# Second-norm transposes taken off the tensor engine: 32x32 vector transposes plus scalar-engine quadrant moves through reused buffers, for all blocks but the last

A Trainium2 kernel in raw Bass, reviewed for correctness before it was run.

## The reference

~~~python
import numpy as np
import jax
import jax.numpy as jnp
def _softmax(x, axis=-1):
    return jax.nn.softmax(x, axis=axis)
def _gelu(x):
    return jax.nn.gelu(x, approximate=True)
def _silu(x):
    return jax.nn.silu(x)
def _sigmoid(x):
    return jax.nn.sigmoid(x)
def _layernorm(x, axis=-1, eps=1e-05):
    m = jnp.mean(x, axis=axis, keepdims=True)
    v = jnp.var(x, axis=axis, keepdims=True)
    return (x - m) / jnp.sqrt(v + eps)
def _scatter_add(tgt, idx, src, axis=0):
    return tgt.at[idx].add(src)
def _segment_sum(src, seg, n):
    return jax.ops.segment_sum(src, seg, n)
kernel_name = 'mk_seq_preln_d1_jaxref_r4_28f100'
def setup_inputs(seed: int=0):
    np.random.seed(seed)
    _w = jnp.asarray
    def _L0_attn_setup():
        import jax, jax.numpy as jnp
        import numpy as np
        D = 512
        EPS = 1e-05
        def _hgrn_scan(a, b):
            def comb(c1, c2):
                a1, b1 = c1
                a2, b2 = c2
                return (a1 * a2, b1 * a2 + b2)
            _, h = jax.lax.associative_scan(comb, (a, b), axis=1)
            return h
        key = jax.random.key(seed)
        ks = jax.random.split(key, 6)
        B, T = (4, 1024)
        gain = 2 ** (-2.5)
        scale = gain * np.sqrt(6.0 / (D + D))
        def w(k):
            return jax.random.uniform(k, (D, D), jnp.float32, -scale, scale)
        return {'hidden_states': jax.random.normal(ks[0], (B, T, D), jnp.float32), 'Wi': w(ks[1]), 'Wf': w(ks[2]), 'Wg': w(ks[3]), 'Wo': w(ks[4]), 'g_norm_weight': jnp.ones((D,), jnp.float32)}
    _L0_attn_in = _L0_attn_setup()
    def _L0_ffn_setup():
        import jax, jax.numpy as jnp
        import numpy as np
        B_, S_, H_, O_ = (4, 512, 512, 512)
        E_, R_ = (8, 16)
        LORA_ALPHA = 16.0
        key = jax.random.key(seed)
        ks = jax.random.split(key, 5)
        x = jax.random.normal(ks[0], (B_, S_, H_), dtype=jnp.float32)
        W = jax.random.normal(ks[1], (O_, H_), dtype=jnp.float32) * 0.02
        gate_w = jax.random.normal(ks[2], (E_, H_), dtype=jnp.float32) * 0.02
        A = jax.random.normal(ks[3], (E_, R_, H_), dtype=jnp.float32) * 0.02
        B = jax.random.normal(ks[4], (E_, O_, R_), dtype=jnp.float32) * 0.02
        return {'x': x, 'W': W, 'gate_w': gate_w, 'A': A, 'B': B}
    _L0_ffn_in = _L0_ffn_setup()
    _d = {'L0_attn_hidden_states': _L0_attn_in['hidden_states'], 'L0_attn_Wi': _L0_attn_in['Wi'], 'L0_attn_Wf': _L0_attn_in['Wf'], 'L0_attn_Wg': _L0_attn_in['Wg'], 'L0_attn_Wo': _L0_attn_in['Wo'], 'L0_attn_g_norm_weight': _L0_attn_in['g_norm_weight'], 'L0_ffn_W': _L0_ffn_in['W'], 'L0_ffn_gate_w': _L0_ffn_in['gate_w'], 'L0_ffn_A': _L0_ffn_in['A'], 'L0_ffn_B': _L0_ffn_in['B']}
    _x0 = _d['L0_attn_hidden_states']
    _d['L0_attn_hidden_states'] = jax.random.normal(jax.random.fold_in(jax.random.key(seed), 1), (2, 2048, 512), dtype=_x0.dtype)
    del _x0
    return _d
def reference(L0_attn_hidden_states, L0_attn_Wi, L0_attn_Wf, L0_attn_Wg, L0_attn_Wo, L0_attn_g_norm_weight, L0_ffn_W, L0_ffn_gate_w, L0_ffn_A, L0_ffn_B):
    def _L0_attn_ref(hidden_states, Wi, Wf, Wg, Wo, g_norm_weight):
        import jax, jax.numpy as jnp
        import numpy as np
        D = 512
        EPS = 1e-05
        def _hgrn_scan(a, b):
            def comb(c1, c2):
                a1, b1 = c1
                a2, b2 = c2
                return (a1 * a2, b1 * a2 + b2)
            _, h = jax.lax.associative_scan(comb, (a, b), axis=1)
            return h
        x = hidden_states
        i_raw = jnp.einsum('btd,de->bte', x, Wi)
        f_raw = jnp.einsum('btd,de->bte', x, Wf)
        i = jax.nn.silu(i_raw) * jax.nn.sigmoid(-f_raw)
        a = jnp.exp(jax.nn.log_sigmoid(f_raw))
        o = _hgrn_scan(a, i)
        g = jnp.einsum('btd,de->bte', x, Wg)
        rms = o * jax.lax.rsqrt(jnp.mean(o * o, axis=-1, keepdims=True) + EPS)
        o = rms * g_norm_weight * (g * jax.nn.sigmoid(g))
        return jnp.einsum('btd,de->bte', o, Wo)
    def _L0_ffn_ref(x, W, gate_w, A, B):
        import jax, jax.numpy as jnp
        import numpy as np
        B_, S_, H_, O_ = (4, 512, 512, 512)
        E_, R_ = (8, 16)
        LORA_ALPHA = 16.0
        bsz, seq, hid = x.shape
        E = gate_w.shape[0]
        x_flat = x.reshape(-1, hid)
        out = x_flat @ W.T
        logits = x_flat @ gate_w.T
        probs = jax.nn.softmax(logits, axis=-1)
        topk_w, topk_idx = jax.lax.top_k(probs, 2)
        topk_w = topk_w / jnp.sum(topk_w, axis=-1, keepdims=True)
        onehot = jax.nn.one_hot(topk_idx, E, dtype=x.dtype)
        wmat = jnp.einsum('tk,tke->te', topk_w, onehot) * LORA_ALPHA
        h = jnp.einsum('th,erh->etr', x_flat, A)
        hw = h * wmat.T[:, :, None]
        lora = jnp.einsum('etr,eor->to', hw, B)
        return (out + lora).reshape(bsz, seq, -1)
    x = L0_attn_hidden_states
    x = x + _L0_attn_ref(_layernorm(x, axis=-1), L0_attn_Wi, L0_attn_Wf, L0_attn_Wg, L0_attn_Wo, L0_attn_g_norm_weight)
    x = x + _L0_ffn_ref(_layernorm(x, axis=-1), L0_ffn_W, L0_ffn_gate_w, L0_ffn_A, L0_ffn_B)
    return x
_drawn_inputs = setup_inputs
def setup_inputs(seed=0):
    import zlib
    import numpy as np
    out = dict(_drawn_inputs(seed))
    spreads = {'L0_attn_g_norm_weight': (1.0, 0.6)}
    factors = {'L0_attn_Wf': 4.79}
    for name, (base, spread) in spreads.items():
        noise = np.random.default_rng([zlib.crc32(name.encode()), seed]).standard_normal(out[name].shape)
        drawn = base * np.exp(spread * noise) if base else spread * noise
        out[name] = jnp.asarray(drawn.astype(out[name].dtype))
    for name, factor in factors.items():
        out[name] = (out[name] * factor).astype(out[name].dtype)
    return out
~~~

## The kernel before

This version passed the check below.

Parts that the change does not touch are left out, as marked.

~~~python
from collections import namedtuple
from contextlib import ExitStack
import concourse.bass as bass
from concourse import mybir
Block = namedtuple("Block", "j par tb")
def hgrn_lora_moe(nc, x_in, xT_in, gn_in, wproj_in, wo_in, wffn_in, wb_in, out):
    F32, F32R, U32 = mybir.dt.float32, mybir.dt.float32r, mybir.dt.uint32
    ALU, ACT = mybir.AluOpType, mybir.ActivationFunctionType
    P = 128
    NSEQ, SEQ, D = x_in.shape
    NT = 4
    TOK = NT * P
    NBLK = NSEQ * SEQ // TOK
    NK = D // P
    ER = wb_in.shape[0]
    FW = wffn_in.shape[2]
    E = FW - D - ER
    R = ER // E
    HALF = FW // 2
    REST = D - HALF
    EPS, ALPHA = 1e-5, 16.0
    PROJ = 3 * NK * P
    QF, QI, QG = range(3)
    SQ = 32
    NSQ = P // SQ
    x_v = x_in.rearrange("b (t n p) d -> b t p n d", n=NT, p=P)
    xT_v = xT_in.rearrange("b (k p) (t m) -> b t p k m", p=P, m=TOK)
    stats_row = nc.dram_tensor("stats_row", [2 * NT, P], F32).ap()
    out_v = out.rearrange("b (t n p) d -> b t n p d", n=NT, p=P)
    ctx = ExitStack()
    with ctx:
        def sb(name, shape, dt=F32):
            return ctx.enter_context(nc.sbuf_tensor(name, shape, dt))
        def pb(name):
            return ctx.enter_context(nc.psum_tensor(name, [P, 512], F32))
        def sem(name):
            return ctx.enter_context(nc.semaphore(name))
# ... lines 38 to 46 left out
        x = [sb(f"x_seq{i}", [P, NT, D]) for i in range(2)]
        x1 = sb("x1", [P, NT, D])
        xn = sb("xn", [P, NT, D])
        outb = sb("outb", [P, 2, D])
        xT = sb("xT", [P, NK, TOK])
        stats_bc = sb("stats_bc", [P, NT, 2, P])
        xnT_h = sb("xnT_h", [P, NK, TOK], F32R)
        xnT_l = sb("xnT_l", [P, NK, TOK], F32R)
        x2T_h = sb("x2T_h", [P, NK, TOK], F32R)
# ... lines 56 to 73 left out
        hw = sb("hw", [P, NT, ER])
        hwT_h = sb("hwT_h", [ER, TOK], F32R)
        hwT_l = sb("hwT_l", [ER, TOK], F32R)
        bn1, ve1 = sb("bn1", [P, NT, 6]), sb("ve1", [P, NT])
        stats1, stats1T = sb("stats1", [P, SQ]), sb("stats1T", [P, SQ])
        mv1 = stats1[:, 0:2 * NT].rearrange("p (n s) -> p n s", s=2)
        bn2, mv2, ve2, rstd2 = (sb(n, s) for n, s in (("bn2", [P, NT, 6]), ("mv2", [P, NT, 2]), ("ve2", [P, NT]), ("rstd2", [P, NT])))
        ms, rr = sb("ms", [P, NT]), sb("rr", [P, NT])
        ident = sb("ident", [P, P])
# ... lines 83 to 88 left out
        def main_e1(n):
            return tp[0] if n == 3 else main[n]
        def main_e2(n):
            return main[(NT + n) % 3]
        def main_c(n):
            return main[(2 * NT + n) % 3]
        def first(b, j):
            return isinstance(b.j, int) and b.j == j
        def wo_bank(b, n):
            return tp[0] if first(b, 0) and n == NT - 1 else main_c(n)
        T1_FIRST = [tp[1], tp[0], main[0], main[1]]
        def tile_of(featT, n):
            return featT[:, :, n * P:(n + 1) * P]
        def by_chunk(psum):
            return psum[:, :].rearrange("p (k t) -> p k t", t=P)
        s_x = [sem("x_seq0_loaded"), sem("x_seq1_loaded")]
        s_xt = [sem(f"x_tile{n}_loaded") for n in range(NT)]
        s_gn = sem("gn_loaded")
        s_xT = sem("xT_loaded")
        s_row, s_bc = sem("stats_row_stored"), sem("stats_broadcast")
        s_out = [sem("out0_stored"), sem("out1_stored")]
        s_const = sem("constants_made")
        s_ident, s_quads = sem("ident_zeroed"), sem("quads_made")
# ... lines 112 to 114 left out
        s_proj = [sem("f_done"), sem("i_done"), sem("g_done")]
        s_t1, s_t2, s_hwt = sem("t1_done"), sem("t2_done"), sem("hwt_done")
        s_e1, s_e2, s_rms, s_c = sem("e1_done"), sem("e2_done"), sem("rms_done"), sem("c_done")
        s_decay, s_inject, s_value, s_gate = sem("decay_ready"), sem("inject_ready"), sem("value_ready"), sem("gate_ready")
        s_sq, s_oghi = sem("osq_ready"), sem("og_hi")
        s_t1hi, s_t2hi, s_hwhi = sem("t1_hi"), sem("t2_hi"), sem("hw_hi")
        s_h, s_topw = sem("h_copied"), sem("topw_ready")
        s_u, s_v, s_scan, s_carry = sem("silu_i"), sem("scan_input"), sem("scan_done"), sem("carry_saved")
        s_w, s_og, s_oglo, s_osum = sem("silu_g"), sem("og_ready"), sem("og_lo"), sem("osum_ready")
        s_oT, s_part = sem("osum_transposed"), sem("osq_part_ready")
        s_t1lo, s_t2lo, s_hwlo = sem("t1_lo"), sem("t2_lo"), sem("hw_lo")
        s_x1w, s_top, s_topi, s_gap = sem("x1_rest"), sem("top_ready"), sem("topi_ready"), sem("gap_ready")
        s_eq, s_pick, s_wmat, s_hw = sem("eq_ready"), sem("pick_ready"), sem("wmat_ready"), sem("hw_ready")
        s_ob, s_ms, s_x1 = sem("out_ready"), sem("ms_ready"), sem("x1_ready")
        s_bn1, s_mv1, s_ve1, s_xn1 = sem("bn1_done"), sem("mv1_done"), sem("ve1_ready"), sem("xn1_ready")
        s_st0, s_stT = sem("stats1_zeroed"), sem("stats_transposed")
        s_cen, s_xnT = sem("xT_centred"), sem("xnT_ready")
        s_bn2, s_mv2, s_ve2, s_xn2 = sem("bn2_done"), sem("mv2_done"), sem("ve2_ready"), sem("xn2_ready")
        s_zero = sem("carry_zeroed")
        s_rstd1, s_rr, s_rstd2 = sem("rstd1_ready"), sem("rr_ready"), sem("rstd2_ready")
        def flow(eng, step):
            step(None, Block(0, 0, 0), Block(1, 1, 0))
            with eng.Fori(0, (NBLK - 2) // 2) as k:
                step(Block(2 * k, 0, k), Block(2 * k + 1, 1, k), Block(2 * k + 2, 0, k + 1))
                step(Block(2 * k + 1, 1, k), Block(2 * k + 2, 0, k + 1), Block(2 * k + 3, 1, k + 1))
            step(Block(NBLK - 2, 0, NBLK // 2 - 1), Block(NBLK - 1, 1, NBLK // 2 - 1), None)
        LAST = Block(NBLK - 1, 1, NBLK // 2 - 1)
        def out_tile(b, n):
            return x1[:, n, :] if b is LAST else outb[:, n % 2, :]
        AREAS = [ap[:, :, :].rearrange("p n d -> p (n d)") for ap in (x1, x[1], xT, outb, xn)]
        GROUPS = []
        def flat(ap):
            return ap.rearrange("p k n -> p (k n)")
        def group(area, src, hi, lo, at=0):
            GROUPS.append((src, AREAS[area][:, at:at + src.shape[1]], hi, lo, area))
        QW = NK * P
        for q in range(3):
# ... lines 152 to 161 left out
        AFTER = {G3: 2, G_WO: G3}
        s_stage = [sem(f"weights{g}_loaded") for g in range(len(GROUPS))]
        BY_POOL = (0, G_FFN0, G_WO, G_FFN1, G_B)
        block = ctx.enter_context(nc.Block())
        @block.sync
        def _(sp):
# ... lines 168 to 171 left out
            def broadcast_stats(b):
                sp.wait_ge(s_stT, b.j)
                for q in range(NSQ):
                    sp.dma_start(stats_row[:, q * SQ:(q + 1) * SQ], stats1T[q * SQ:q * SQ + 2 * NT, :]).then_inc(s_row, 16)
                sp.wait_ge(s_row, NSQ * 16 * b.j)
                sp.dma_start(stats_bc[:, :, :, :].rearrange("p n s t -> p (n s t)"),
                             stats_row.rearrange("c t -> (c t)").partition_broadcast(P)).then_inc(s_bc, 16)
            def store_out(b):
                for n in range(NT):
                    sp.wait_ge(s_ob, NT * b.j + n + 1)
                    sp.dma_start(out_v[b.par, b.tb, n], out_tile(b, n)).then_inc(s_out[n % 2], 16)
            def load_x_tile(n):
                sp.dma_start(x[0][:, n, :], x_v[0, 0][:, n, :]).then_inc(s_xt[n], 16)
# ... lines 185 to 207 left out
            def step(prev, now, nxt):
                if prev is not None and nxt is not None:
                    sp.wait_ge(s_x1, NT * now.j)
                    load_x(nxt)
                    sp.wait_ge(s_t1lo, NK * now.j + NK)
# ... lines 213 to 219 left out
            for i in range(2):
                sp.wait_ge(s_out[i], NBLK * NT // 2 * 16)
        @block.gpsimd
        def _(pool):
# ... lines 224 to 234 left out
            def centre(b):
                pool.wait_ge(s_bc, 16 * b.j)
                pool.wait_ge(s_xT, 16 * b.j)
                for k in range(NK):
                    part = xT[:, k, :].rearrange("p (n t) -> p n t", t=P)
                    nc.gpsimd.tensor_tensor(part, part, stats_bc[:, :, 0, :], ALU.subtract).then_inc(s_cen, 1)
            def split_weights(g):
                _, raw, hi, lo, _ = GROUPS[g]
# ... lines 243 to 249 left out
                pool.wait_ge(s_whi, g + 1)
                nc.gpsimd.tensor_tensor(lo, raw, hi.bitcast(F32), ALU.subtract).then_inc(s_wlo_pool, 1)
            for n in range(NT):
                pool.wait_ge(s_ve1, n + 1)
# ... lines 254 to 259 left out
            def step(prev, now, nxt):
# ... lines 261 to 265 left out
                if nxt is not None:
                    centre(nxt)
                pool.wait_ge(s_ms, NSQ * (now.j + 1))
                nc.gpsimd.tensor_tensor(rr[:, :], ms[:, :], minus_half[:, :], ALU.pow).then_inc(s_rr, 1)
                for n in range(NT):
                    pool.wait_ge(s_ve2, NT * now.j + n + 1)
                    nc.gpsimd.tensor_tensor(rstd2[:, n:n + 1], ve2[:, n:n + 1], minus_half[:, 0:1],
                                            ALU.pow).then_inc(s_rstd2, 1)
            flow(pool, step)
        @block.scalar
        def _(act):
            def split_weights(g):
                _, raw, hi, _, _ = GROUPS[g]
                if g == G_WO:
                    act.wait_ge(s_gnw, NK)
                else:
                    act.wait_ge(s_stage[g], 16)
                nc.scalar.activation(hi, raw, ACT.Copy).then_inc(s_whi, 1)
            def first_t1_hi(n):
                act.wait_ge(s_t1, n + 1)
                nc.scalar.activation(tile_of(xnT_h, n), by_chunk(T1_FIRST[n]), ACT.Copy).then_inc(s_t1hi, 1)
            def t1_hi(now, b, k):
                if k == 0:
                    act.wait_ge(s_proj[QG], NK * now.j + NK)
                act.wait_ge(s_xnT, NK * (b.j - 1) + k + 1)
                nc.scalar.activation(xnT_h[:, k, :], xT[:, k, :], ACT.Copy).then_inc(s_t1hi, 1)
            def t2_hi(b, n):
                act.wait_ge(s_t2, NT * b.j + n + 1)
                nc.scalar.activation(tile_of(x2T_h, n), by_chunk(tp[n % 2]), ACT.Copy).then_inc(s_t2hi, 1)
            def forget(b, c):
                act.wait_ge(s_proj[QF], NK * b.j + c + 1)
                if not (first(b, 0) and c == 0):
                    act.wait_ge(s_scan, NK * b.j + c)
                if c > 1:
                    act.wait_ge(s_osum, (NK - 1) * b.j + c - 1)
                elif c == 0 and not first(b, 0):
                    act.wait_ge(s_part, b.j)
                nc.scalar.activation(decay[:, :], bank[QF][:, :], ACT.Sigmoid).then_inc(s_decay, 1)
                nc.scalar.activation(inject[:, :], bank[QF][:, :], ACT.Sigmoid, scale=-1.0).then_inc(s_inject, 1)
            def put(b, c):
                act.wait_ge(s_proj[QI], NK * b.j + c + 1)
                nc.scalar.activation(value[:, :], bank[QI][:, :], ACT.Sigmoid).then_inc(s_value, 1)
            def output_gate(b, c):
                act.wait_ge(s_proj[QG], NK * b.j + c + 1)
                if not (first(b, 0) and c == 0):
                    act.wait_ge(s_oglo, NK * b.j + c)
                nc.scalar.activation(gate[:, :], bank[QG][:, :], ACT.Sigmoid).then_inc(s_gate, 1)
            def square(b, c):
                act.wait_ge(s_scan, NK * b.j + c + 1)
                if c == 0:
                    if not first(b, 0):
                        act.wait_ge(s_oT, b.j)
                    dst = osum
                else:
                    dst = inject
                nc.scalar.activation(dst[:, :], o[:, :], ACT.Square).then_inc(s_sq, 1)
            def og_hi(b, c):
                act.wait_ge(s_og, NK * b.j + c + 1)
                if c == 0 and not first(b, 0):
                    act.wait_ge(s_c, NT * b.j)
                nc.scalar.activation(ogT_h[:, c, :], gate[:, :], ACT.Copy).then_inc(s_oghi, 1)
            def expert_inputs(b):
                if b is LAST:
                    t2_hi(b, 0)
                    t2_hi(b, 1)
                for n in range(NT):
                    if b is LAST and n + 2 < NT:
                        t2_hi(b, n + 2)
                    act.wait_ge(s_e1, NT * b.j + n + 1)
                    nc.scalar.activation(h[:, n, :], main_e1(n)[:, REST:HALF], ACT.Copy).then_inc(s_h, 1)
                act.wait_ge(s_gap, b.j + 1)
                nc.scalar.activation(topw[:, :, 0], gap[:, :], ACT.Sigmoid).then_inc(s_topw, 1)
                nc.scalar.activation(topw[:, :, 1], gap[:, :], ACT.Sigmoid, scale=-1.0).then_inc(s_topw, 1)
            def hw_hi(b):
                act.wait_ge(s_hwt, b.j + 1)
                nc.scalar.activation(hwT_h[:, :], tp[0][:, :], ACT.Copy).then_inc(s_hwhi, 1)
            act.wait_ge(s_const, 2)
            nc.scalar.activation(topw[:, :, 0], minus_half[:, :], ACT.Sigmoid).then_inc(s_table, 1)
            for n in range(NT):
# ... lines 345 to 347 left out
            def step(prev, now, nxt):
                if prev is None:
                    split_weights(G1)
                    split_weights(G2)
                for c in range(NK):
                    forget(now, c)
                    if prev is None and c > 0:
                        split_weights((G_FFN0, G_WO, G_FFN1)[c - 1])
                    put(now, c)
                    if prev is not None and c == 3:
                        hw_hi(prev)
                    if prev is None and c == 0:
                        split_weights(G3)
                    if prev is None and c == 3:
                        split_weights(G_B)
                    output_gate(now, c)
                    if prev is not None and c == 1:
                        t2_hi(prev, 2)
                        t2_hi(prev, 3)
                    square(now, c)
                    if prev is not None and c == 0:
                        t2_hi(prev, 0)
                        t2_hi(prev, 1)
                    og_hi(now, c)
                    if prev is not None and c == 1:
                        expert_inputs(prev)
                if nxt is not None:
                    for k in range(NK):
                        t1_hi(now, nxt, k)
                if prev is not None:
                    act.wait_ge(s_hw, prev.j + 1)
            flow(act, step)
            expert_inputs(LAST)
            hw_hi(LAST)
        @block.vector
        def _(dve):
            def split_weights(g):
                _, raw, hi, lo, _ = GROUPS[g]
                dve.wait_ge(s_whi, g + 1)
                nc.vector.tensor_tensor(lo, raw, hi.bitcast(F32), ALU.subtract).then_inc(s_wlo, 1)
            def norm1_stats(b):
                dve.wait_ge(s_x[b.par], 16 * (b.tb + b.par))
# ... lines 390 to 404 left out
            def norm1_apply(b, k):
                dve.wait_ge(s_cen, NK * (b.j - 1) + k + 1)
                part = xT[:, k, :].rearrange("p (n t) -> p n t", t=P)
                nc.vector.tensor_tensor(part, part, stats_bc[:, :, 1, :], ALU.mult).then_inc(s_xnT, 1)
            def first_t1_lo(n):
                dve.wait_ge(s_t1hi, n + 1)
                nc.vector.tensor_tensor(tile_of(xnT_l, n), by_chunk(T1_FIRST[n]), tile_of(xnT_h, n).bitcast(F32),
                                        ALU.subtract).then_inc(s_t1lo, 1)
            def t1_lo(b, k):
                dve.wait_ge(s_t1hi, NK * b.j + k + 1)
                nc.vector.tensor_tensor(xnT_l[:, k, :], xT[:, k, :], xnT_h[:, k, :].bitcast(F32),
                                        ALU.subtract).then_inc(s_t1lo, 1)
            def t2_lo(b, n):
                dve.wait_ge(s_t2hi, NT * b.j + n + 1)
                nc.vector.tensor_tensor(tile_of(x2T_l, n), by_chunk(tp[n % 2]), tile_of(x2T_h, n).bitcast(F32),
                                        ALU.subtract).then_inc(s_t2lo, 1)
            def silu_i(b, c):
                dve.wait_ge(s_value, NK * b.j + c + 1)
                nc.vector.tensor_tensor(value[:, :], bank[QI][:, :], value[:, :], ALU.mult).then_inc(s_u, 1)
            def scan(b, c):
                dve.wait_ge(s_u, NK * b.j + c + 1)
                dve.wait_ge(s_inject, NK * b.j + c + 1)
                nc.vector.tensor_tensor(value[:, :], value[:, :], inject[:, :], ALU.mult).then_inc(s_v, 1)
                dve.wait_ge(s_v, NK * b.j + c + 1)
                if not (first(b, 0) and c == 0):
                    dve.wait_ge(s_sq, NK * b.j + c)
                state = carry[:, b.par, c:c + 1]
                nc.vector.tensor_tensor_scan(o[:, :], decay[:, :], value[:, :], state,
                                             ALU.mult, ALU.add).then_inc(s_scan, 1)
                dve.wait_ge(s_scan, NK * b.j + c + 1)
                nc.vector.tensor_copy(state, o[:, TOK - 1:TOK]).then_inc(s_carry, 1)
            def gated(b, c):
                dve.wait_ge(s_gate, NK * b.j + c + 1)
# ... lines 438 to 440 left out
                if c > 0:
                    dve.wait_ge(s_sq, NK * b.j + c + 1)
                    if c > 1:
                        dve.wait_ge(s_osum, (NK - 1) * b.j + c - 1)
                    nc.vector.tensor_tensor(osum[:, :], osum[:, :], inject[:, :], ALU.add).then_inc(s_osum, 1)
            def og_lo(b, c):
                dve.wait_ge(s_oghi, NK * b.j + c + 1)
                nc.vector.tensor_tensor(ogT_l[:, c, :], gate[:, :], ogT_h[:, c, :].bitcast(F32),
                                        ALU.subtract).then_inc(s_oglo, 1)
            def expert_inputs(b):
                for n in range(NT):
# ... lines 452 to 460 left out
                    nc.vector.max_index(topi[:, n, :], top[:, n, :], logits).then_inc(s_topi, 1)
                nc.vector.tensor_tensor(gap[:, :], top[:, :, 0], top[:, :, 1], ALU.subtract).then_inc(s_gap, 1)
                dve.wait_ge(s_topi, NT * b.j + NT)
                nc.vector.tensor_tensor(pick[:, :, :, :],
# ... lines 465 to 480 left out
            def hw_lo(b):
                dve.wait_ge(s_hwhi, b.j + 1)
                nc.vector.tensor_tensor(hwT_l[:, :], tp[0][:, :], hwT_h[:, :].bitcast(F32),
                                        ALU.subtract).then_inc(s_hwlo, 1)
            def final(b, n, src):
                dve.wait_ge(s_e2, NT * b.j + n + 1)
                if n >= 2 and b is not LAST:
                    dve.wait_ge(s_out[n % 2], b.j * (NT // 2 * 16) + 16)
                if n == 0:
                    dve.wait_ge(s_x1w, NT * b.j + NT)
# ... lines 491 to 495 left out
            def partial_sums(b):
                dve.wait_ge(s_oT, b.j + 1)
                nc.vector.tensor_reduce(osq_part[:, :], inject[:, :].rearrange("p (b j) -> p b j", j=SQ),
                                        mybir.AxisListType.X, ALU.add).then_inc(s_part, 1)
            def mean_square(b):
                dve.wait_ge(s_rms, b.j + 1)
                for q in range(NSQ):
                    rows = slice(q * SQ, (q + 1) * SQ)
                    sums = tp[1][rows, 0:NT * NSQ].rearrange("p (n s) -> p n s", s=NSQ)
                    nc.vector.tensor_scalar(ms[rows, :], sums[:, :, q], 1.0 / D, EPS, ALU.mult, ALU.add).then_inc(s_ms, 1)
            def residual(b, n):
                dve.wait_ge(s_c, NT * b.j + n + 1)
                if n == 0:
                    dve.wait_ge(s_rr, b.j + 1)
                nc.vector.scalar_tensor_tensor(x1[:, n, :], wo_bank(b, n)[:, :], rr[:, n:n + 1], x[b.par][:, n, :],
                                               ALU.mult, ALU.add).then_inc(s_x1, 1)
                dve.wait_ge(s_x1, NT * b.j + n + 1)
                nc.vector.bn_stats(bn2[:, n, :], x1[:, n, :]).then_inc(s_bn2, 1)
                dve.wait_ge(s_zero, 1)
                dve.wait_ge(s_bn2, NT * b.j + n + 1)
                nc.vector.bn_aggr(mv2[:, n, :], bn2[:, n, :]).then_inc(s_mv2, 1)
                dve.wait_ge(s_mv2, NT * b.j + n + 1)
                nc.vector.tensor_scalar(ve2[:, n:n + 1], mv2[:, n, 1:2], EPS, None, ALU.add).then_inc(s_ve2, 1)
            def norm2_apply(b, n):
                dve.wait_ge(s_rstd2, NT * b.j + n + 1)
                if n == 0:
                    if first(b, 0):
                        dve.wait_ge(s_wlo_pool, len(BY_POOL))
                    else:
                        dve.wait_ge(s_t2, NT * b.j)
                nc.vector.tensor_scalar(xn[:, n, :], x1[:, n, :], mv2[:, n, 0:1], rstd2[:, n:n + 1],
                                        ALU.subtract, ALU.mult).then_inc(s_xn2, 1)
            nc.vector.memset(stats1[:, :], 0.0).then_inc(s_st0, 1)
            nc.vector.memset(carry[:, :, :], 0.0).then_inc(s_zero, 1)
            dve.wait_ge(s_st0, 1)
            dve.wait_ge(s_const, 1)
            for q in range(NSQ):
                rows = slice(q * SQ, (q + 1) * SQ)
                nc.vector.tensor_copy(quads[rows, :].rearrange("p (s i) -> p s i", i=SQ),
                                      ident[rows, rows].unsqueeze(1).broadcast_to([SQ, NSQ, SQ])).then_inc(s_quads, 1)
            def first_norm_stats(n):
                dve.wait_ge(s_xt[n], 16)
# ... lines 538 to 542 left out
            def first_norm_apply(n):
                dve.wait_ge(s_rstd1, n + 1)
                nc.vector.tensor_scalar(xn[:, n, :], x[0][:, n, :], mv1[:, n, 0:1], mv1[:, n, 1:2],
                                        ALU.subtract, ALU.mult).then_inc(s_xn1, 1)
            first_norm_stats(0)
            for n in range(1, NT):
# ... lines 549 to 558 left out
            def step(prev, now, nxt):
# ... lines 560 to 562 left out
                for c in range(NK):
                    silu_i(now, c)
                    if c == 2 and prev is not None and nxt is not None:
                        norm1_send(nxt)
                    if prev is not None and c == 3:
                        hw_lo(prev)
                    scan(now, c)
                    if prev is None and c == 0:
                        split_weights(G3)
                    if prev is not None and c == 1:
                        t2_lo(prev, 2)
                        t2_lo(prev, 3)
                    gated(now, c)
                    if prev is not None and c == 0:
                        t2_lo(prev, 0)
                        t2_lo(prev, 1)
                    og_lo(now, c)
                    if c == 1:
                        if prev is not None:
                            expert_inputs(prev)
                        if nxt is not None:
                            norm1_stats(nxt)
                    if c == 2 and prev is None:
                        norm1_send(nxt)
                squares_transposed(now)
# ... lines 588 to 601 left out
                    t1_lo(nxt, NK - 1)
                if prev is not None:
                    mean_square(now)
                residual(now, 0)
                for n in range(1, NT):
                    residual(now, n)
                    norm2_apply(now, n - 1)
                    if nxt is None and n > 1:
                        t2_lo(now, n - 2)
                norm2_apply(now, NT - 1)
                if prev is not None:
                    dve.wait_ge(s_hwt, prev.j + 1)
                    for i in range(2):
                        dve.wait_ge(s_out[i], (prev.j + 1) * (NT // 2 * 16))
            flow(dve, step)
            expert_inputs(LAST)
            hw_lo(LAST)
            for n, src in enumerate((main_e2(0), main_e2(1), bank[0], bank[1])):
                final(LAST, n, src)
        @block.tensor
        def _(pe):
            def product(dst, terms, start=True, stop=True):
                for t, (lh, ll, rh, rl) in enumerate(terms):
                    nc.tensor.matmul(dst, lh, rh, start=start and t == 0, stop=False)
                    nc.tensor.matmul(dst, lh, rl, start=False, stop=False)
                    last = nc.tensor.matmul(dst, ll, rh, start=False, stop=stop and t == len(terms) - 1)
                return last
            def tok(n):
                return slice(n * P, (n + 1) * P)
            def transposes(b, n, dst, sem_xn, sem_done):
                pe.wait_ge(sem_xn, NT * b.j + n + 1)
                for k in range(NK):
                    last = nc.tensor.transpose(dst[:, k * P:(k + 1) * P], xn[:, n, k * P:(k + 1) * P], ident[:, :])
                last.then_inc(sem_done, 1)
            def norm2_transposes(b, n):
                if n == 0 and not first(b, NBLK - 1):
                    pe.wait_ge(s_x1, NT * b.j + NT)
                if n == 1:
                    pe.wait_ge(s_ms, NSQ * (b.j + 1))
                elif n > 1:
                    pe.wait_ge(s_t2lo, NT * b.j + n - 1)
                transposes(b, n, tp[n % 2], s_xn2, s_t2)
            def projection(b, c, q, half=None):
                cols = slice(0, TOK) if half is None else slice(half * TOK // 2, (half + 1) * TOK // 2)
                free = (s_inject, s_u, s_w)[q]
                if not (first(b, 0) and c == 0):
                    pe.wait_ge(free, NK * b.j + c)
                if first(b, 0) and (q == QF or c == 0):
                    if (c, q) == (0, QF):
                        pe.wait_ge(s_wlo_pool, 1)
                    else:
                        pe.wait_ge(s_wlo, q if c == 0 else (G1, G2, G3)[c - 1])
                if c == 0 and q == QF and first(b, 0):
                    pe.wait_ge(s_t1lo, NT // 2 if half == 0 else NT)
                for k in range(NK):
                    if c == 0 and q == QF and not first(b, 0):
                        pe.wait_ge(s_t1lo, NK * b.j + k + 1)
                    last = product(bank[q][:, cols], [(wproj_h[:, c, q, k, :], wproj_l[:, c, q, k, :],
                                                       xnT_h[:, k, cols], xnT_l[:, k, cols])],
                                   start=k == 0, stop=k == NK - 1)
                if half != 0:
                    last.then_inc(s_proj[q], 1)
            def expert_first(b, n):
                pe.wait_ge(s_t2lo, NT * b.j + n + 1)
                if n < 3:
                    pe.wait_ge(s_x1, NT * b.j + n + 2)
                if n == 0:
                    if first(b, 0):
                        pe.wait_ge(s_wlo_pool, len(BY_POOL))
                terms = [(x2T_h[:, k, tok(n)], x2T_l[:, k, tok(n)], wffn_h[:, k, HALF:FW], wffn_l[:, k, HALF:FW])
                         for k in range(NK)]
                product(main_e1(n)[:, 0:HALF], terms).then_inc(s_e1, 1)
            def lora_transposes(b):
                pe.wait_ge(s_hw, b.j + 1)
                pe.wait_ge(s_t2lo, NT * b.j + NT - 1)
                for n in range(NT):
                    last = nc.tensor.transpose(tp[0][0:ER, tok(n)], hw[:, n, :], ident[:, :])
                last.then_inc(s_hwt, 1)
            def expert_second(b, n):
                if n == 0:
                    pe.wait_ge(s_hwlo, b.j + 1)
                if n < 3:
                    pe.wait_ge(s_x1w, NT * b.j + n + 2)
                else:
                    pe.wait_ge(s_ob, NT * b.j + 1)
                dst = main_e2(n)
                product(dst[:, 0:D], [(hwT_h[:, tok(n)], hwT_l[:, tok(n)], wb_h[:, :], wb_l[:, :])], stop=False)
                terms = [(x2T_h[:, k, tok(n)], x2T_l[:, k, tok(n)], wffn_h[:, k, 0:HALF], wffn_l[:, k, 0:HALF])
                         for k in range(NK)]
                product(dst[:, 0:HALF], terms, start=False).then_inc(s_e2, 1)
            def rms_sums(b):
                pe.wait_ge(s_part, b.j + 1)
                if first(b, 0):
                    pe.wait_ge(s_quads, NSQ)
                else:
                    pe.wait_ge(s_t2lo, NT * b.j)
                nc.tensor.matmul(tp[1][:, 0:NT * NSQ], quads[:, :], osq_part[:, :], start=True,
                                 stop=True).then_inc(s_rms, 1)
            def attention_out(b, n):
                if n == 0:
                    pe.wait_ge(s_oglo, NK * (b.j + 1))
                if n < 3:
                    pe.wait_ge(s_ob, NT * (b.j - 1) + n + 2)
                else:
                    pe.wait_ge(s_x1, NT * b.j + 1)
                terms = [(ogT_h[:, k, tok(n)], ogT_l[:, k, tok(n)], wo_h[:, k, :], wo_l[:, k, :]) for k in range(NK)]
                product(main_c(n)[:, :], terms).then_inc(s_c, 1)
            def first_attention_out(b):
                def terms(n, ks):
                    return [(ogT_h[:, k, tok(n)], ogT_l[:, k, tok(n)], wo_h[:, k, :], wo_l[:, k, :]) for k in ks]
                pe.wait_ge(s_wlo_pool, 3)
                pe.wait_ge(s_oglo, NK - 1)
# ... lines 714 to 721 left out
                for _ in range(fillers):
                    nc.tensor.matmul(bank[QF][:, 0:P], ident[:, :], ident[:, :], start=True, stop=True)
                transposes(Block(0, 0, 0), n, T1_FIRST[n], s_xn1, s_t1)
            projection(Block(0, 0, 0), 0, QF, half=0)
            def step(prev, now, nxt):
                projection(now, 0, QF, half=1 if prev is None else None)
                projection(now, 0, QI)
                projection(now, 0, QG)
                projection(now, 1, QF)
                if prev is not None:
                    norm2_transposes(prev, 0)
                    norm2_transposes(prev, 1)
                projection(now, 1, QI)
                projection(now, 1, QG)
                if prev is not None:
                    norm2_transposes(prev, 2)
                    norm2_transposes(prev, 3)
                    for n in range(NT):
                        expert_first(prev, n)
                for q in range(3):
                    projection(now, 2, q)
                projection(now, 3, QF)
                projection(now, 3, QI)
                if prev is not None:
                    lora_transposes(prev)
                projection(now, 3, QG)
# ... lines 748 to 750 left out
                if prev is None:
                    first_attention_out(now)
                    return
                rms_sums(now)
                for n in range(NT):
                    attention_out(now, n)
                    if nxt is None and n > 1:
                        norm2_transposes(now, n - 2)
            flow(pe, step)
            expert_first(LAST, 0)
            norm2_transposes(LAST, 2)
            expert_first(LAST, 1)
            norm2_transposes(LAST, 3)
            expert_first(LAST, 2)
            expert_first(LAST, 3)
# ... lines 766 to 771 left out
            def lora(n):
                for cols, start in ((slice(0, HALF), False), (slice(HALF, D), True)):
                    last = product(dst[n][:, cols], [(hwT_h[:, tok(n)], hwT_l[:, tok(n)], wb_h[:, cols], wb_l[:, cols])],
                                   start=start)
                last.then_inc(s_e2, 1)
            w_half(0)
            w_half(1)
            lora_transposes(LAST)
            w_half(2)
            pe.wait_ge(s_hwlo, NBLK)
            for n in range(3):
                lora(n)
            w_half(3)
            lora(3)
def kernel(L0_attn_hidden_states, L0_attn_Wi, L0_attn_Wf, L0_attn_Wg, L0_attn_Wo, L0_attn_g_norm_weight,
# ... lines 787 to 790 left out
    P = 128
    x = np.ascontiguousarray(L0_attn_hidden_states)
    D = x.shape[-1]
    NK = D // P
    E, R, _ = L0_ffn_A.shape
# ... lines 796 to 805 left out
    ins = [nc.dram_tensor(name, a.shape, mybir.dt.from_np(a.dtype), kind="ExternalInput").ap() for name, a in arrays.items()]
    out = nc.dram_tensor("out", x.shape, mybir.dt.from_np(x.dtype), kind="ExternalOutput").ap()
# ... lines 808 to 810 left out
~~~

## The change

The normalised residual that feeds the expert layer was transposed by TensorE through PSUM banks `tp[0]` and `tp[1]`. For every block except the last, VectorE now normalises into `o` and transposes 32x32 squares into `xn`. ScalarE moves the squares to their target quadrants in `stats_bc` (first half) and `outb` (second half), and the high/low split then runs over half a block at a time. This frees TensorE time and the transpose banks in the steady state, while the last block keeps the old path.

~~~diff
--- before.py
+++ after.py
@@ -22,8 +22,9 @@
     PROJ = 3 * NK * P
     QF, QI, QG = range(3)
     SQ = 32
     NSQ = P // SQ
+    MOVES = 2 * NSQ * NSQ
     x_v = x_in.rearrange("b (t n p) d -> b t p n d", n=NT, p=P)
     xT_v = xT_in.rearrange("b (k p) (t m) -> b t p k m", p=P, m=TOK)
     stats_row = nc.dram_tensor("stats_row", [2 * NT, P], F32).ap()
     out_v = out.rearrange("b (t n p) d -> b t n p d", n=NT, p=P)
@@ -98,8 +99,10 @@
             return tp[0] if first(b, 0) and n == NT - 1 else main_c(n)
         T1_FIRST = [tp[1], tp[0], main[0], main[1]]
         def tile_of(featT, n):
             return featT[:, :, n * P:(n + 1) * P]
+        def half_of(featT, i):
+            return featT[:, :, i * TOK // 2:(i + 1) * TOK // 2]
         def by_chunk(psum):
             return psum[:, :].rearrange("p (k t) -> p k t", t=P)
         s_x = [sem("x_seq0_loaded"), sem("x_seq1_loaded")]
         s_xt = [sem(f"x_tile{n}_loaded") for n in range(NT)]
@@ -128,8 +131,9 @@
         s_ob, s_ms, s_x1 = sem("out_ready"), sem("ms_ready"), sem("x1_ready")
         s_bn1, s_mv1, s_ve1, s_xn1 = sem("bn1_done"), sem("mv1_done"), sem("ve1_ready"), sem("xn1_ready")
         s_st0, s_stT = sem("stats1_zeroed"), sem("stats_transposed")
         s_cen, s_xnT = sem("xT_centred"), sem("xnT_ready")
+        s_x2sq, s_x2mv = sem("x2_squares_transposed"), sem("x2_squares_moved")
         s_bn2, s_mv2, s_ve2, s_xn2 = sem("bn2_done"), sem("mv2_done"), sem("ve2_ready"), sem("xn2_ready")
         s_zero = sem("carry_zeroed")
         s_rstd1, s_rr, s_rstd2 = sem("rstd1_ready"), sem("rr_ready"), sem("rstd2_ready")
         def flow(eng, step):
@@ -138,8 +142,10 @@
                 step(Block(2 * k, 0, k), Block(2 * k + 1, 1, k), Block(2 * k + 2, 0, k + 1))
                 step(Block(2 * k + 1, 1, k), Block(2 * k + 2, 0, k + 1), Block(2 * k + 3, 1, k + 1))
             step(Block(NBLK - 2, 0, NBLK // 2 - 1), Block(NBLK - 1, 1, NBLK // 2 - 1), None)
         LAST = Block(NBLK - 1, 1, NBLK // 2 - 1)
+        moved = [ap.rearrange("p (k t) -> p k t", k=NK) for ap in (
+            stats_bc[:, :, :, :].rearrange("p n s t -> p (n s t)"), outb[:, :, :].rearrange("p n d -> p (n d)"))]
         def out_tile(b, n):
             return x1[:, n, :] if b is LAST else outb[:, n % 2, :]
         AREAS = [ap[:, :, :].rearrange("p n d -> p (n d)") for ap in (x1, x[1], xT, outb, xn)]
         GROUPS = []
@@ -288,10 +294,24 @@
                 if k == 0:
                     act.wait_ge(s_proj[QG], NK * now.j + NK)
                 act.wait_ge(s_xnT, NK * (b.j - 1) + k + 1)
                 nc.scalar.activation(xnT_h[:, k, :], xT[:, k, :], ACT.Copy).then_inc(s_t1hi, 1)
+            def x2_moves(b, i, groups):
+                act.wait_ge(s_x2sq, NT * b.j + (i + 1) * NT // 2)
+                if i == 0 and not first(b, 0):
+                    act.wait_ge(s_e2, NT * b.j)
+                for q in groups:
+                    for r in range(NSQ):
+                        src = xn[q * SQ:(q + 1) * SQ, i * NT // 2:(i + 1) * NT // 2, :].rearrange(
+                            "p n (k r t) -> p k r n t", r=NSQ, t=SQ)[:, :, r]
+                        dst = moved[i][r * SQ:(r + 1) * SQ].rearrange(
+                            "p k (n q t) -> p k n q t", q=NSQ, t=SQ)[:, :, :, q]
+                        nc.scalar.activation(dst, src, ACT.Copy).then_inc(s_x2mv, 1)
+            def x2_hi(b, i):
+                act.wait_ge(s_x2mv, MOVES * b.j + (i + 1) * MOVES // 2)
+                nc.scalar.activation(half_of(x2T_h, i), moved[i], ACT.Copy).then_inc(s_t2hi, NT // 2)
             def t2_hi(b, n):
-                act.wait_ge(s_t2, NT * b.j + n + 1)
+                act.wait_ge(s_t2, n + 1)
                 nc.scalar.activation(tile_of(x2T_h, n), by_chunk(tp[n % 2]), ACT.Copy).then_inc(s_t2hi, 1)
             def forget(b, c):
                 act.wait_ge(s_proj[QF], NK * b.j + c + 1)
                 if not (first(b, 0) and c == 0):
@@ -353,28 +373,29 @@
                     forget(now, c)
                     if prev is None and c > 0:
                         split_weights((G_FFN0, G_WO, G_FFN1)[c - 1])
                     put(now, c)
+                    if prev is not None and c == 0:
+                        x2_moves(prev, 1, (0, 1))
                     if prev is not None and c == 3:
                         hw_hi(prev)
                     if prev is None and c == 0:
                         split_weights(G3)
                     if prev is None and c == 3:
                         split_weights(G_B)
                     output_gate(now, c)
-                    if prev is not None and c == 1:
-                        t2_hi(prev, 2)
-                        t2_hi(prev, 3)
                     square(now, c)
                     if prev is not None and c == 0:
-                        t2_hi(prev, 0)
-                        t2_hi(prev, 1)
+                        x2_moves(prev, 1, (2, 3))
+                        x2_hi(prev, 1)
                     og_hi(now, c)
                     if prev is not None and c == 1:
                         expert_inputs(prev)
                 if nxt is not None:
                     for k in range(NK):
                         t1_hi(now, nxt, k)
+                    x2_moves(now, 0, range(NSQ))
+                    x2_hi(now, 0)
                 if prev is not None:
                     act.wait_ge(s_hw, prev.j + 1)
             flow(act, step)
             expert_inputs(LAST)
@@ -413,8 +434,12 @@
             def t1_lo(b, k):
                 dve.wait_ge(s_t1hi, NK * b.j + k + 1)
                 nc.vector.tensor_tensor(xnT_l[:, k, :], xT[:, k, :], xnT_h[:, k, :].bitcast(F32),
                                         ALU.subtract).then_inc(s_t1lo, 1)
+            def x2_lo(b, i):
+                dve.wait_ge(s_t2hi, NT * b.j + (i + 1) * NT // 2)
+                nc.vector.tensor_tensor(half_of(x2T_l, i), moved[i], half_of(x2T_h, i).bitcast(F32),
+                                        ALU.subtract).then_inc(s_t2lo, NT // 2)
             def t2_lo(b, n):
                 dve.wait_ge(s_t2hi, NT * b.j + n + 1)
                 nc.vector.tensor_tensor(tile_of(x2T_l, n), by_chunk(tp[n % 2]), tile_of(x2T_h, n).bitcast(F32),
                                         ALU.subtract).then_inc(s_t2lo, 1)
@@ -516,16 +541,23 @@
                 nc.vector.bn_aggr(mv2[:, n, :], bn2[:, n, :]).then_inc(s_mv2, 1)
                 dve.wait_ge(s_mv2, NT * b.j + n + 1)
                 nc.vector.tensor_scalar(ve2[:, n:n + 1], mv2[:, n, 1:2], EPS, None, ALU.add).then_inc(s_ve2, 1)
             def norm2_apply(b, n):
-                dve.wait_ge(s_rstd2, NT * b.j + n + 1)
+                last = first(b, NBLK - 1)
                 if n == 0:
                     if first(b, 0):
                         dve.wait_ge(s_wlo_pool, len(BY_POOL))
                     else:
-                        dve.wait_ge(s_t2, NT * b.j)
-                nc.vector.tensor_scalar(xn[:, n, :], x1[:, n, :], mv2[:, n, 0:1], rstd2[:, n:n + 1],
+                        dve.wait_ge(s_x2mv, MOVES * b.j)
+                    if not last:
+                        dve.wait_ge(s_sq, NK * b.j + NK)
+                dve.wait_ge(s_rstd2, NT * b.j + n + 1)
+                dst = xn[:, n, :] if last else o[:, :]
+                nc.vector.tensor_scalar(dst, x1[:, n, :], mv2[:, n, 0:1], rstd2[:, n:n + 1],
                                         ALU.subtract, ALU.mult).then_inc(s_xn2, 1)
+                if not last:
+                    dve.wait_ge(s_xn2, NT * b.j + n + 1)
+                    nc.vector.transpose(xn[:, n, :], o[:, :]).then_inc(s_x2sq, 1)
             nc.vector.memset(stats1[:, :], 0.0).then_inc(s_st0, 1)
             nc.vector.memset(carry[:, :, :], 0.0).then_inc(s_zero, 1)
             dve.wait_ge(s_st0, 1)
             dve.wait_ge(s_const, 1)
@@ -569,14 +601,12 @@
                     scan(now, c)
                     if prev is None and c == 0:
                         split_weights(G3)
                     if prev is not None and c == 1:
-                        t2_lo(prev, 2)
-                        t2_lo(prev, 3)
+                        x2_lo(prev, 1)
                     gated(now, c)
                     if prev is not None and c == 0:
-                        t2_lo(prev, 0)
-                        t2_lo(prev, 1)
+                        x2_lo(prev, 0)
                     og_lo(now, c)
                     if c == 1:
                         if prev is not None:
                             expert_inputs(prev)
@@ -607,13 +637,14 @@
                     residual(now, n)
                     norm2_apply(now, n - 1)
                     if nxt is None and n > 1:
                         t2_lo(now, n - 2)
+                if prev is not None:
+                    for i in range(2):
+                        dve.wait_ge(s_out[i], (prev.j + 1) * (NT // 2 * 16))
                 norm2_apply(now, NT - 1)
                 if prev is not None:
                     dve.wait_ge(s_hwt, prev.j + 1)
-                    for i in range(2):
-                        dve.wait_ge(s_out[i], (prev.j + 1) * (NT // 2 * 16))
             flow(dve, step)
             expert_inputs(LAST)
             hw_lo(LAST)
             for n, src in enumerate((main_e2(0), main_e2(1), bank[0], bank[1])):
@@ -633,10 +664,8 @@
                 for k in range(NK):
                     last = nc.tensor.transpose(dst[:, k * P:(k + 1) * P], xn[:, n, k * P:(k + 1) * P], ident[:, :])
                 last.then_inc(sem_done, 1)
             def norm2_transposes(b, n):
-                if n == 0 and not first(b, NBLK - 1):
-                    pe.wait_ge(s_x1, NT * b.j + NT)
                 if n == 1:
                     pe.wait_ge(s_ms, NSQ * (b.j + 1))
                 elif n > 1:
                     pe.wait_ge(s_t2lo, NT * b.j + n - 1)
@@ -672,9 +701,8 @@
                          for k in range(NK)]
                 product(main_e1(n)[:, 0:HALF], terms).then_inc(s_e1, 1)
             def lora_transposes(b):
                 pe.wait_ge(s_hw, b.j + 1)
-                pe.wait_ge(s_t2lo, NT * b.j + NT - 1)
                 for n in range(NT):
                     last = nc.tensor.transpose(tp[0][0:ER, tok(n)], hw[:, n, :], ident[:, :])
                 last.then_inc(s_hwt, 1)
             def expert_second(b, n):
@@ -693,9 +721,9 @@
                 pe.wait_ge(s_part, b.j + 1)
                 if first(b, 0):
                     pe.wait_ge(s_quads, NSQ)
                 else:
-                    pe.wait_ge(s_t2lo, NT * b.j)
+                    pe.wait_ge(s_ms, NSQ * b.j)
                 nc.tensor.matmul(tp[1][:, 0:NT * NSQ], quads[:, :], osq_part[:, :], start=True,
                                  stop=True).then_inc(s_rms, 1)
             def attention_out(b, n):
                 if n == 0:
@@ -727,16 +755,11 @@
                 projection(now, 0, QF, half=1 if prev is None else None)
                 projection(now, 0, QI)
                 projection(now, 0, QG)
                 projection(now, 1, QF)
-                if prev is not None:
-                    norm2_transposes(prev, 0)
-                    norm2_transposes(prev, 1)
                 projection(now, 1, QI)
                 projection(now, 1, QG)
                 if prev is not None:
-                    norm2_transposes(prev, 2)
-                    norm2_transposes(prev, 3)
                     for n in range(NT):
                         expert_first(prev, n)
                 for q in range(3):
                     projection(now, 2, q)
~~~

## The check

The check is the build for the chip, then a run in the instruction-level simulator with its race detector on. The run must end, and the outputs must be finite and agree with the reference within bounds. The ways it can end:

A. it passes
B. a data race: two accesses to the same memory (SBUF, PSUM or DRAM) that nothing orders, a PSUM bank conflict among them
C. a semaphore race: a wait that different increments can meet, or an increment or clear that is not ordered with a wait and can change what the wait sees
D. deadlock or hang: instructions wait on each other for ever, whether the build finds the cycle, the simulator stops, or the run times out
E. NaN or inf turns up in an output or on the way
F. wrong values: finite, but they differ from the reference by more than the check allows
G. a read of memory that was never written or still holds another tile's data, or an access out of bounds
H. the build refuses the kernel: no space, an operand or instruction that the hardware rules do not allow, or a check of the builder such as low-precision accumulation
I. the chip stops the program with an error

## The review, before the run

**Layout.** The vector transpose leaves `xn[q*32+a, n, c*32+t]` holding token `n*128+q*32+t`, feature `c*32+a`, with `c = 4k+r`. The move reads `"p n (k r t) -> p k r n t"` at `r` and writes partitions `r*32..` at `(n q t)` with `q` fixed. That is `x2T[r*32+a, k, token]`, which is correct. Sixteen moves per half fill all 128 partitions and 4x256 columns, so nothing is left unwritten. Each pattern has three free dims and 32 partitions starting at a multiple of 32.

**Counts.**
- `s_x2mv`: 32 per block. `x2_hi` waits for `32j+16` and `32j+32`.
- `norm2_apply(b, 0)` waits for `MOVES * b.j`. For block 7 that is 224 = 7*32.
- `s_t2hi` and `s_t2lo` rise by 2 per half, still 4 per block. `expert_first` waits for `4j+1..4j+4`, and each half covers the tiles it releases. Block 7 continues from 28 in single steps.
- `s_t2` now counts only the last block, and `t2_hi` waits for `n + 1` to match.
- `s_xn2` still gets 4 per block, so the last `transposes` wait for 29..32 is met.

**`stats_bc` as `moved[0]`.** ScalarE overwrites it after `t1_hi(now, nxt, 3)`, which waited for every `s_xnT`. Both `centre` and `norm1_apply` have therefore read it. The next broadcast waits for `s_stT`, which should come from `norm1_send(nxt)` at c == 2 (its body is not shown). `x2_lo(prev, 0)` runs at c == 0, behind `x2_hi`. Safe.

**`outb` as `moved[1]`.** The `s_out` waits now stand before `norm2_apply(now, NT - 1)`, so `s_x2sq` reaching `4j+4` implies the stores are finished. `final(prev, ...)` rewrites `outb` after `x2_lo(prev, 1)`. For block 0 `outb` may hold staged weights. The kept `s_wlo_pool` wait and VectorE order finish their readers first.

**`xn`, `x2T_h`, `x2T_l`.** `s_x2mv` protects `xn`. Half 0 waits for `s_e2 >= NT*b.j`, the last reader of the previous `x2T`. Half 1 follows in ScalarE order. `x2_lo` inherits this through `s_t2hi`.

**`tp` banks.**
- `expert_first(B0, 3)` writes `tp[0]`, which `residual(B0, 3)` reads. TensorE has already waited for `s_x1 >= 4` at n == 2.
- Later blocks are covered by the `s_hwlo` wait in `expert_second`.
- `rms_sums` waits for `NSQ * b.j`, the previous `mean_square` reads of `tp[1]`.
- For the last block, `expert_first(LAST, 2)` waits for 31 before `lora_transposes` reuses `tp[0]`.

**Deadlock.** The end-of-step `x2_moves(now, 0)` needs `expert_second(prev)`, whose ScalarE input `hw_hi(prev)` was issued at c == 3. It also needs two `norm2_apply` calls, which need nothing from ScalarE beyond `t1_hi`. Half 1 needs only the previous step's VectorE tail. The earlier `s_out` wait depends on `store_out(prev)`, and SP's visible waits do not depend on the last norm.

**Least trust: `o` as scratch.** The ScalarE reader is closed by `s_sq >= NK*b.j + NK`, and write-then-transpose by `s_xn2`. Tiles 0 to 1 and 1 to 2 have `residual` waits between them. From tile 2 to tile 3, `transpose(xn[:, 2], o)` is followed by `tensor_scalar` into `o`, and no wait covers that transpose. This is a write after a read on one in-order engine. The Trainium skill's VectorE page says the next op does not start until the pipe empties, and its measured hazards are reads after writes. It should stand unless the detector demands a semaphore there too.

A second small doubt is `then_inc(..., NT // 2)` on compute instructions, since every visible compute increment before was 1. A third is a hidden wait on `s_t2` with the old counts, though none of the visible code has one.

Numerics are unchanged, because the moves are fp32 copies.

A 71%, B 12%, C 2%, D 4%, E 1%, F 3%, G 1%, H 5%, I 1%

Forecast: A

## The result

The version failed with a data race.

~~~text
RaceCondition: Single-core race (core 0)
WRITE(o) without proper synchronization with prior op READ(o) which is DVE instruction #109, but this WRITE is only synchronized with DVE instructions through #108.
Prior Instruction I-1146 : DVE StreamTranspose wait:S[xn2_ready]>=3 out=[dt.float32@xn_set+1024:[[2048, 128], [1, 512]]] in=[dt.float32@o_set:[[512, 128], [1, 512]]]  update:S[x2_squares_transposed]++1
Current Instruction I-1148 : DVE TensorScalarPtr wait:S[rstd2_ready]>=4 out=[dt.float32@o_set:[[512, 128], [1, 512]]] in=[dt.float32@x1_set+1536:[[2048, 128], [1, 512]], dt.float32@mv2_set+6:[[8, 128], [1, 1]], dt.float32@rstd2_set+3:[[4, 128], [1, 1]]] op0=AluOpType.subtract reverse0=False op1=AluOpType.mult reverse1=False apply_transpose=False is_tensor_scalar_addr=False is_scalar_tensor_tensor=False is_tensor_tensor_scan=False negate_second_output=False  update:S[xn2_ready]++1
~~~

## The repair

A later version passed the same check. Against the failing version:

~~~diff
--- before.py
+++ after.py
@@ -544,18 +544,20 @@
             def norm2_apply(b, n):
                 last = first(b, NBLK - 1)
                 if n == 0:
                     if first(b, 0):
                         dve.wait_ge(s_wlo_pool, len(BY_POOL))
                     else:
                         dve.wait_ge(s_x2mv, MOVES * b.j)
                     if not last:
                         dve.wait_ge(s_sq, NK * b.j + NK)
+                elif not last:
+                    dve.wait_ge(s_x2sq, NT * b.j + n)
                 dve.wait_ge(s_rstd2, NT * b.j + n + 1)
                 dst = xn[:, n, :] if last else o[:, :]
                 nc.vector.tensor_scalar(dst, x1[:, n, :], mv2[:, n, 0:1], rstd2[:, n:n + 1],
                                         ALU.subtract, ALU.mult).then_inc(s_xn2, 1)
                 if not last:
                     dve.wait_ge(s_xn2, NT * b.j + n + 1)
                     nc.vector.transpose(xn[:, n, :], o[:, :]).then_inc(s_x2sq, 1)
             nc.vector.memset(stats1[:, :], 0.0).then_inc(s_st0, 1)
             nc.vector.memset(carry[:, :, :], 0.0).then_inc(s_zero, 1)
~~~

## Why

**The fault.** `norm2_apply` uses `o` as one scratch buffer for four tiles of each block but the last. For tile n it writes `o` with `nc.vector.tensor_scalar(dst, x1[:, n, :], ...)`, waits on `s_xn2`, and reads `o` with `nc.vector.transpose(xn[:, n, :], o[:, :]).then_inc(s_x2sq, 1)`. The wait on `s_xn2` orders the read after the write of the same tile. No line in `norm2_apply` orders the write of the block's next tile after this tile's read. VectorE never waits on `s_x2sq`; only `x2_moves` on ScalarE does.

**Which trip.** The prior instruction waits for `S[xn2_ready]>=3` and writes `xn_set+1024`. With `NT * b.j + n + 1 = 3` and an offset of 2*512, that is block 0, tile 2. The current instruction waits for `S[rstd2_ready]>=4` and reads `x1_set+1536`, so it is block 0, tile 3.

**Why "only through #108".** The last VectorE completion that VectorE has observed at this point is the tile 2 `tensor_scalar`, through `s_xn2 >= 3`. It comes directly before the transpose in VectorE's code, which fits #108 and #109.

The other wait, `s_rstd2 >= 4`, reaches back less far. GpSimd raises it after `s_ve2 >= 4`, which VectorE raised in `residual(now, 3)`, and that call precedes `norm2_apply(now, 2)`. So neither wait covers the transpose.

**Why not an earlier tile.** The code order is `residual(1)`, `norm2_apply(0)`, `residual(2)`, `norm2_apply(1)`, `residual(3)`, `norm2_apply(2)`, `norm2_apply(3)`. Before each of the first two reuses of `o` stands a `residual`, which waits on `s_x1`, `s_bn2` and `s_mv2` for VectorE instructions issued after the transpose. The message counts synchronisation as "through" an instruction number, so a wait on a later VectorE instruction covers the earlier ones. Between tiles 2 and 3 there is no `residual`.

Blocks 1 to 6 have the same gap. Their `s_out` waits concern stores of the previous block and do not cover the transpose. The report names only block 0.

**The repair.** The two added lines are

`elif not last:`
`dve.wait_ge(s_x2sq, NT * b.j + n)`

For tile 3 the wait needs `4*b.j + 3`, which is reached only when the tile 2 transpose has completed. The write to `o` then follows the read by a real completion wait, so this orders the accesses and does not merely silence the check. It cannot block for ever, because the transpose it waits for precedes it on the same engine and needs nothing later.

For n = 1 and n = 2 the wait repeats what the `residual` waits already give. For n = 0 no new wait was needed: block 0 has no earlier transpose of `o`, and in later blocks `s_x2mv >= MOVES * b.j` follows ScalarE's wait for all earlier transposes.

The diff contains nothing else, and that version passed. The quadrant moves, the reuse of `stats_bc` and `outb`, the moved `s_out` waits, the increments of `NT // 2` and the renumbered `s_t2` are unchanged in it, so none of them caused the failure.

**Not settled.** A version with the wait at n = 3 alone was not run. The failing run gives no output values, so it does not show whether the simulated data went wrong.

## On a chip

Nothing shown settles it. The Trainium skill's VectorE page measures stale data for a read after a write on one engine without a semaphore, but it gives no measurement for a write after a read such as this one. If the tile 3 write did overtake the read, the transposed tile 2 in `xn` would hold tile 3 values wherever it did; the pipeline flush described there makes that less likely, but the same page says that an instruction which is not held starts earlier.

## The review in hindsight

The review found the exact place and then chose another letter. It wrote "From tile 2 to tile 3, `transpose(xn[:, 2], o)` is followed by `tensor_scalar` into `o`, and no wait covers that transpose", named `o` as the least trusted spot, and gave B only 12%.

The step that went wrong is the one from "This is a write after a read on one in-order engine" to "It should stand", backed by the claim that the next op does not start until the pipe empties. Apart from the closing "unless the detector demands a semaphore there too", issue order on one engine was taken as ordering. The page it cites calls that flush a start-to-start gap and adds that an op which is not held starts earlier. Both instructions start at partition 0 for every SBUF operand, so its model gives no reason to hold the second one.

The code also gave a hint. In the same function VectorE waits on its own `s_xn2` before the transpose, and `residual` waits on `s_x1`, `s_bn2` and `s_mv2`, all raised by VectorE. Those waits order reads after writes, so by themselves they do not show that a write after a read needs one, but they show that completion on that engine is tracked by semaphores here, and `s_x2sq` has no waiter on VectorE. The check includes a race detector, so an admitted unordered pair was a reason to forecast B.

Its reading of tiles 0 to 1 and 1 to 2 as covered by `residual` waits fits the report.

## What to carry to other kernels

When a change turns an existing buffer into scratch that one engine writes and reads in a loop, check both directions: the read after the write, and the next trip's write after that read. In this run the race detector did not take VectorE's program order as ordering for a write after a read; it asked for a wait that covers the reader. List the self-waits between every two successive trips, because the last trips of a software-pipelined loop can lose the instructions whose waits covered the earlier ones.
